# A change to a kernel

A Trainium2 kernel in raw Bass. Each change is traced through the code before it is run; then its result is given, and at the end why.

## The inputs

From the reference program:

~~~python
kernel_name = 'mk_gnn_resnorm_d1_gnn_r8_579c97'
_drawn_inputs = setup_inputs
def setup_inputs(seed: int=0):
    np.random.seed(seed)
    _w = jnp.asarray
    def _rec_inputs():
        import jax
        import jax.numpy as jnp
        _gk = jax.random.key(seed)
        x = -0.0001006 + 1 * jax.random.normal(jax.random.fold_in(_gk, 1), (6250, 96), jnp.float32)
        _s = jax.random.randint(jax.random.fold_in(_gk, 2), (50000,), 0, 6250, jnp.int32)
        _d = jax.random.randint(jax.random.fold_in(_gk, 3), (50000,), 0, 6250, jnp.int32)
        _loop = jnp.arange(6250, dtype=jnp.int32)
        src = jnp.concatenate([_s, _d, _loop])
        dst = jnp.concatenate([_d, _s, _loop])
        _o = jnp.argsort(dst, stable=True)
        src = src[_o]
        dst = dst[_o]
        return (x, src, dst)
    x, src, dst = _rec_inputs()
    def _L0_gnn_setup():
        import jax, jax.numpy as jnp
        import numpy as np
        N_NODES = 6250
        N_EDGES = 100000
        D_MODEL = 96
        HEADS = 4
        key = jax.random.key(seed)
        ks = jax.random.split(key, 6)
        scale = 1.0 / np.sqrt(D_MODEL)
        return {'embeds': jax.random.normal(ks[0], (N_NODES, D_MODEL), dtype=jnp.float32), 'qW': jax.random.normal(ks[1], (D_MODEL, D_MODEL), dtype=jnp.float32) * scale, 'kW': jax.random.normal(ks[2], (D_MODEL, D_MODEL), dtype=jnp.float32) * scale, 'vW': jax.random.normal(ks[3], (D_MODEL, D_MODEL), dtype=jnp.float32) * scale, 'rows': jax.random.randint(ks[4], (N_EDGES,), 0, N_NODES, dtype=jnp.int32), 'cols': jax.random.randint(ks[5], (N_EDGES,), 0, N_NODES, dtype=jnp.int32)}
    _L0_gnn_all = _L0_gnn_setup()
    _L0_gnn_in = {k: v for k, v in _L0_gnn_all.items() if k in ('qW', 'kW', 'vW')}
    del _L0_gnn_all
    return {'x': x, 'src': src, 'dst': dst, 'L0_gnn_qW': _L0_gnn_in['qW'], 'L0_gnn_kW': _L0_gnn_in['kW'], 'L0_gnn_vW': _L0_gnn_in['vW']}
def setup_inputs(seed=0):
    import zlib
    import numpy as np
    out = dict(_drawn_inputs(seed))
    spreads = {}
    factors = {}
    for name, (base, spread) in spreads.items():
        noise = np.random.default_rng([zlib.crc32(name.encode()), seed]).standard_normal(out[name].shape)
        drawn = base * np.exp(spread * noise) if base else spread * noise
        out[name] = jnp.asarray(drawn.astype(out[name].dtype))
    for name, factor in factors.items():
        out[name] = (out[name] * factor).astype(out[name].dtype)
    return out
~~~

## The kernel

This version passes the check below. Parts that the changes do not touch are left out, as marked.

~~~python
import concourse.bass as bass
from concourse import mybir
from contextlib import ExitStack
def gnn(nc, x, src, dst, qW, kW, vW, out):
    f32, i32, u16 = mybir.dt.float32, mybir.dt.int32, mybir.dt.uint16
    f16, bf16 = mybir.dt.float16, mybir.dt.bfloat16
    ALU = mybir.AluOpType
    ACT = mybir.ActivationFunctionType
    AX = mybir.AxisListType
    P = 128
    N, D = x.shape
    E = src.shape[0]
    HEADS = 4
    DH = D // HEADS
    NB = (N + P - 1) // P
    LASTB = N - (NB - 1) * P
    EP, EC = 125, E // 125
    assert EP * EC == E
    RW = D + HEADS
    U = 5
    R = 8
    SU = 10
    KD = 4
    L = 2
    LS = 4
    Y = 6
    GC = [180, 280, 390]
    G = len(GC)
    assert sum(GC) == EC and all(c % SU == 0 for c in GC)
    GT = [-(-((EP * c + NB * (P - 1)) // P) // U) * U for c in GC]
    PATTERN = [(1,) * R, (1,) * R]
    H = SU
    GK = [c // H for c in GC]
    ROUNDS = [[(k, min(k + 10, K)) for k in range(0, K, 10)] for K in GK]
    TV0 = [sum(len(r) for r in ROUNDS[:g]) for g in range(G + 1)]
    KMAX = max(GK)
    C0 = [sum(GC[:g]) for g in range(G + 1)]
    V0 = [c // SU for c in C0]
    B0 = [sum(GT[:g]) // U for g in range(G + 1)]
    T0 = [b * U for b in B0]
    NT, NBT = T0[G], B0[G]
    CMAX, TMAX = max(GC), max(GT)
    assert TMAX + 1 <= 512 and P * TMAX < 1 << 16
    PC = 7
    NPC = NB // PC
    assert NPC * PC == NB
    PLAN = []
    def plan_iters(m, count):
        end = m + count
        looped = min(max(m, R), end)
        reps = max(0, min(end, NBT - L) - looped) // R
        PLAN.append(("iters", m, 0, [None] * (looped - m)))
        PLAN.append(("loop", looped, reps, 0, 0, (0,) * R))
        PLAN.append(("iters", looped + reps * R, 0, [None] * (end - looped - reps * R)))
        return end
    def plan_woven(m, g, pattern):
        v, end = V0[g], V0[g + 1]
        assert m >= R and sum(pattern) % 2 == 0
        PLAN.append(("iters", m, g, [v, v + 1]))
        m, v = m + 2, v + 2
        reps = (end - v) // sum(pattern)
        PLAN.append(("loop", m, reps, g, v, pattern))
        m, v = m + reps * R, v + reps * sum(pattern)
        units = []
        for k in range(2 * R):
            if v <= end:
                units.append(v if pattern[k % R] else None)
                v += pattern[k % R]
        PLAN.append(("iters", m, g, units))
        return m + len(units)
    def plan():
        def rank(g):
            return ([f"mark{i}" for i in range(4)] + [f"tally{r}" for r in range(len(ROUNDS[g]))]
                    + ["pay", "pair0", "pair1", "pair2", "count", "base0", "base1"]
                    + [f"sel{i}" for i in range(7)] + ["table", "tree", "own"])
        project_after = {"mark0": (0,), "count": (1,), "base0": (2, 3), "sel0": (4,), "table": (5, 6)}
        for name in rank(0):
            PLAN.append(("piece", name, 0))
            for i in project_after.get(name, ()):
                PLAN.append(("piece", "project", i))
        PLAN.append(("sort", 0, V0[0], V0[1]))
        PLAN.append(("piece", "unpack", 0))
        m = plan_iters(-L, L)
        for g in range(G - 1):
            end = B0[g + 1] - LS
            pattern = PATTERN[g]
            here = len(PLAN)
            woven = plan_woven(R, g + 1, pattern) - R
            del PLAN[here:]
            spare = end - m - woven
            assert spare > 0
            names = rank(g + 1)
            at = 0
            for k in range(spare):
                m = plan_iters(m, 1)
                to = len(names) * (k + 1) // spare
                for name in names[at:to]:
                    PLAN.append(("piece", name, g + 1))
                at = to
            m = plan_woven(m, g + 1, pattern)
            m = plan_iters(m, end - m)
            PLAN.append(("piece", "unpack", g + 1))
        plan_iters(m, NBT + 2 - m)
    plan()
    kv_dram = nc.dram_tensor("kv_table", [NB * P, 2 * D], f32).ap()
    with ExitStack() as ctx:
        def sb(name, shape, dt):
            return ctx.enter_context(nc.sbuf_tensor(name, shape, dt))
        def pb(name, shape, dt):
            return ctx.enter_context(nc.psum_tensor(name, shape, dt))
        def sem(name):
            return ctx.enter_context(nc.semaphore(name))
        iota_i = sb("iota_i", [P, TMAX + 1], i32)
        iota_f = sb("iota_f", [P, TMAX + 1], f32)
        iota_s = sb("iota_s", [P, P, SU], f16)
        pos_h = sb("pos_h", [EP, GC[0]], f16)
        iota_u = sb("iota_u", [P, NB], u16)
        part_i = sb("part_i", [P, 1], i32)
        part_f = sb("part_f", [P, 1], f32)
        ident_f = sb("ident_f", [P, P], f32)
        iota_t = sb("iota_t", [P, P, U], bf16)
        ident_bf = sb("ident_bf", [P, P], bf16)
        tri_h = sb("tri_h", [P, P], f16)
        ones_h = sb("ones_h", [P, P], f16)
        ident_h = sb("ident_h", [P, P], f16)
        w_all = sb("w_all", [D, 3 * D], f32)
        xlast = sb("xlast", [P, D], f32)
        qt = sb("qt", [P, NB, D], f32)
# ... lines 129 to 136 left out
        pos_t = sb("pos_t", [EP, EC], f32)
        rank_u = sb("rank_u", [EP, CMAX], u16)
        same_u = sb("same_u", [EP, CMAX], u16)
        steps_m = sb("steps_m", [P, NB * CMAX], f16)
        place_m = sb("place_m", [EP, max(14 * CMAX, 6 * P * SU)], u16)
        kst_m = sb("kst_m", [EP, NB * (KMAX + 2)], f16)
        kb_m = sb("kb_m", [EP, NB * (KMAX + 2)], u16)
# ... lines 144 to 146 left out
        step_lo = sb("step_lo", [EP, NB], i32)
        need_i = sb("need_i", [P, NB], i32)
        need = sb("need", [P, NB], f32)
        tend = sb("tend", [P, NB], f32)
        tdiag = sb("tdiag", [P, NB], f32)
        tend_p = sb("tend_p", [P, 1], f32)
        after = sb("after", [P, TMAX], f16)
        firstp = sb("firstp", [P, NB], f32)
        endp = sb("endp", [P, NB], f32)
        LW = P * SU
# ... lines 157 to 160 left out
        theta = steps_m[0:EP, 0:2 * SU * (TMAX + 1)].rearrange("p (i c t) -> p i c t", i=2, c=SU)
        cum_a = sb("cum_a", [P, TMAX + 1], f32)
        cum_b = sb("cum_b", [P, TMAX + 1], f32)
        dif_a = sb("dif_a", [P, TMAX], i32)
        dif_b = iota_i
        dst_s = sb("dst_s", [P, NT], i32)
        loc_s = sb("loc_s", [P, NT], bf16)
        blk_s = sb("blk_s", [1, NT], i32)
        kv = sb("kv", [P, R, U, 2 * D], f32)
        ohb = sb("ohb", [P, 4, P, U], bf16)
        onehT = sb("onehT", [P, 2, U * P], f32)
        oneh = sb("oneh", [P, 2, U, P], f32)
        T1 = GT[0] + 1
        iota_d = oneh[:, :, :, :].rearrange("p i u n -> p (i u n)").bitcast(f16)[:, 0:T1 * KD]
        iota_d = iota_d.rearrange("p (t c) -> p t c", c=KD)
        theta_d = onehT[0:EP, :, :].rearrange("p i n -> p (i n)").bitcast(f16)[:, 0:2 * T1 * KD]
# ... lines 177 to 188 left out
        CH = PC * D
# ... lines 190 to 200 left out
        ps_a = pb("ps_a", [P, 512], f32)
        ps_b = pb("ps_b", [P, 512], f32)
# ... lines 203 to 216 left out
        s_iota = sem("s_iota")
# ... lines 218 to 225 left out
        s_own = sem("s_own")
# ... lines 227 to 231 left out
        s_after = sem("s_after")
        s_tab = sem("s_tab")
        s_blk = sem("s_blk")
        s_pos = sem("s_pos")
        s_lhs = sem("s_lhs")
        s_one_lhs = sem("s_one_lhs")
        s_theta = sem("s_theta")
        s_bin = sem("s_bin")
        s_cum = sem("s_cum")
        s_sorted = sem("s_sorted")
        s_loc = sem("s_loc")
        s_acc0 = sem("s_acc0")
        s_kv = [sem(f"s_kv{i}") for i in range(R)]
        s_oneT = sem("s_oneT")
# ... lines 246 to 266 left out
        def wait(eng, s, v):
            if not (isinstance(v, int) and v <= 0):
                eng.wait_ge(s, v)
# ... lines 270 to 345 left out
            sp.wait_ge(s_out, 16 * (NPC + 1))
        @block.gpsimd
        def _(pool):
            nc.gpsimd.iota(iota_i[:, :], [[1, TMAX + 1]], base=0, channel_multiplier=0).then_inc(s_iota, 1)
            nc.gpsimd.iota(part_i[:, :], [[1, 1]], base=0, channel_multiplier=1).then_inc(s_iota, 1)
            nc.gpsimd.memset(ones_h[:, :], 1.0).then_inc(s_iota, 1)
            nc.gpsimd.memset(xlast[:, :], 0.0).then_inc(s_xpad, 1)
            def copy_q(i):
                pool.wait_ge(s_prjc, PC * (i + 1))
                nc.gpsimd.tensor_copy(qt[:, i * PC:(i + 1) * PC, :], stg[:, i % 3, :, 0:D]).then_inc(s_qi, 1)
            for i in range(NPC):
                copy_q(i)
# ... lines 358 to 388 left out
        def _(pe):
# ... lines 390 to 415 left out
            def tally(g, r):
                C, K = GC[g], GK[g]
                marks = steps_m[0:EP, 0:NB * C].rearrange("p (b c) -> p b c", b=NB)
                a, b = ROUNDS[g][r]
                ps = (ps_a, ps_b)[r % 2]
                if r == 0:
                    pe.wait_ge(s_mark, g + 1)
                    wait(pe, s_cum, g)
                if r >= 2:
                    pe.wait_ge(s_tev, TV0[g] + r - 1)
                for j in range(H):
                    last = nc.tensor.matmul(ps[0:EP, 0:NB * (b - a)], ident_h[0:EP, 0:EP],
                                            marks[:, :, j * K + a:j * K + b], start=j == 0, stop=j == H - 1)
                last.then_inc(s_tally, 1)
# ... lines 430 to 432 left out
                nc.tensor.matmul(ps_a[:, 64:64 + NB], ones_h[0:EP, :], cnt[:, :],
                                 start=True, stop=True).then_inc(s_pre, 1)
            def table(g):
                pe.wait_ge(s_after, g + 1)
                nc.tensor.matmul(ps_a[:, 0:GT[g]], ones_h[:, :], after[:, 0:GT[g]],
                                 start=True, stop=True).then_inc(s_tab, 1)
            def unit(g, v, vm):
                w = GT[g] + 1
                first = isinstance(v, int) and v == V0[g]
                last = isinstance(v, int) and v == V0[g + 1] - 1
                if first:
                    pe.wait_ge(s_blk, g + 1)
                pe.wait_ge(s_lhs, v + 1)
                pe.wait_ge(s_theta, v + 1)
                for j in range(SU):
                    for ps, lhs in ((ps_a, lhs_a), (ps_b, lhs_b)):
                        steps = theta_d[:, vm, :, j] if g == 0 and j < KD else theta[:, vm, j, 0:w]
                        mm = nc.tensor.matmul(ps[:, 0:w], lhs[:, vm, :, j], steps,
                                              start=first and j == 0, stop=last and j == SU - 1)
                mm.then_inc(s_bin, 1)
# ... lines 453 to 482 left out
                    last.then_inc(s_ot, 1)
                if sorts:
                    unit(*sorts)
            follow(pe, tiles, unit, {"project": project, "count": count, "table": table,
                                     **{f"tally{r}": lambda g, r=r: tally(g, r) for r in range(len(ROUNDS[G - 1]))}})
        @block.scalar
        def _(act):
# ... lines 490 to 508 left out
            def unit(g, v, vm, halves=(0, 1)):
                if isinstance(v, int) and v == V0[g]:
                    act.wait_ge(s_pos, g + 1)
                if 0 in halves:
                    wait(act, s_bin, v - 1)
                    act.sem_inc(s_past, 1)
                w = GT[g] + 1
                for j in range(KD if g == 0 else 0, SU):
                    if j * 2 // SU in halves:
                        last = nc.scalar.activation(theta[:, vm, j, 0:w], iota_f[0:EP, 0:w], ACT.Sign, scale=-1.0,
                                                    bias=pos_t[:, bass.ds(v * SU + j, 1)])
                if 1 in halves:
                    last.then_inc(s_theta, 1)
            def tally(g, r):
                K = GK[g]
                a, b = ROUNDS[g][r]
                if r == 0:
                    wait(act, s_pos, g)
                act.wait_ge(s_tally, TV0[g] + r + 1)
                kst = kst_m[:, 0:NB * (K + 2)].rearrange("p (b k) -> p b k", b=NB)
                nc.scalar.activation(kst[:, :, 2 + a:2 + b],
                                     (ps_a, ps_b)[r % 2][0:EP, 0:NB * (b - a)].rearrange("p (b k) -> p b k", b=NB),
                                     ACT.Copy).then_inc(s_tev, 1)
            def unpack(g):
                w = GT[g] + 1
                act.wait_ge(s_bin, V0[g + 1])
                wait(act, s_sorted, g)
                nc.scalar.activation(cum_a[:, 0:w], ps_a[:, 0:w], ACT.Copy)
                nc.scalar.activation(cum_b[:, 0:w], ps_b[:, 0:w], ACT.Copy).then_inc(s_cum, 1)
                act.wait_ge(s_sorted, g + 1)
            def tiles(m, mm, sorts):
                if sorts:
                    unit(*sorts, halves=(0,))
# ... lines 542 to 558 left out
                                         ACT.Copy).then_inc(s_onf, 1)
                if sorts:
                    unit(*sorts, halves=(1,))
            follow(act, tiles, unit, {"project": project, "unpack": unpack,
                                      **{f"tally{r}": lambda g, r=r: tally(g, r) for r in range(len(ROUNDS[G - 1]))}})
            act.wait_ge(s_wv, NBT)
            for i in range(NPC + 2):
# ... lines 566 to 580 left out
        def _(dve):
            own = [0]
            def link(ins):
                own[0] += 1
                ins.then_inc(s_own, 1)
                dve.wait_ge(s_own, own[0])
# ... lines 587 to 595 left out
                                    ALU.is_equal).then_inc(s_const, 1)
            link(nc.vector.tensor_copy(iota_s[:, :, :],
                                       iota_f[:, 0:P].unsqueeze(2).to_broadcast([P, P, SU])))
            link(nc.vector.tensor_copy(iota_d, iota_f[:, 0:T1].unsqueeze(2).to_broadcast([P, T1, KD])))
            dve.wait_ge(s_const, 1)
            def group_views(g):
                C, K = GC[g], GK[g]
                return (C, steps_m[0:EP, 0:NB * C].rearrange("p (b c) -> p b c", b=NB),
                        place_m[:, 0:14 * C].rearrange("p (b c) -> p b c", c=C),
                        kst_m[:, 0:NB * (K + 2)].rearrange("p (b k) -> p b k", b=NB),
                        kb_m[:, 0:NB * (K + 2)].rearrange("p (b k) -> p b k", b=NB))
# ... lines 607 to 633 left out
            def pair(g, i):
                C, K = GC[g], GK[g]
# ... lines 636 to 644 left out
            def count(g):
                K = GK[g]
                _, _, _, kst, _ = group_views(g)
                dve.wait_ge(s_tev, TV0[g + 1])
                link(nc.vector.tensor_reduce(cnt_f[:, :], kst[:, :, 2:K + 2], axis=AX.X, op=ALU.add))
                nc.vector.tensor_copy(cnt[:, :], cnt_f[:, :]).then_inc(s_cnt, 1)
                dve.wait_ge(s_pre, g + 1)
                link(nc.vector.tensor_scalar(need_i[:, :], ps_a[:, 64:64 + NB], float(P - 1), None, ALU.add))
                link(nc.vector.tensor_scalar(need_i[:, :], need_i[:, :], 7, None, ALU.logical_shift_right))
                link(nc.vector.tensor_copy(need[:, :], need_i[:, :]))
                link(nc.vector.tensor_tensor_scan(tend[:, :], need[:, :], need[:, :], 0.0, ALU.add, ALU.max))
                link(nc.vector.tensor_tensor(tdiag[:, :], tend[:, :], ident_f[:, 0:NB], ALU.mult))
                link(nc.vector.tensor_reduce(tend_p[:, :], tdiag[:, :], axis=AX.X, op=ALU.add))
                link(nc.vector.tensor_tensor(need[:, :], tend[:, :], need[:, :], ALU.subtract))
                link(nc.vector.scalar_tensor_tensor(firstp[:, :], need[:, :], float(P), ps_a[:, 0:NB],
                                                    ALU.mult, ALU.add))
                nc.vector.tensor_scalar(after[:, 0:GT[g]], iota_f[:, 0:GT[g]], tend_p[:, 0:1], None,
                                        ALU.is_ge).then_inc(s_after, 1)
                link(nc.vector.tensor_tensor(endp[0:EP, :], firstp[0:EP, :], cnt_f[:, :], ALU.add))
                nc.vector.tensor_copy(step_i[:, 0:1], firstp[0:EP, 0:1])
                link(nc.vector.tensor_tensor(step_i[:, 1:NB], firstp[0:EP, 1:NB], endp[0:EP, 0:NB - 1],
                                             ALU.subtract))
                link(nc.vector.tensor_scalar(step_lo[:, :], step_i[:, :], 1023, None, ALU.bitwise_and))
                nc.vector.tensor_copy(kst[:, :, 1], step_lo[:, :])
                link(nc.vector.tensor_tensor(kst[:, :, 0], step_i[:, :], step_lo[:, :], ALU.subtract))
            def table(g):
                dve.wait_ge(s_tab, g + 1)
                nc.vector.tensor_scalar(blk_s[0:1, T0[g]:T0[g + 1]], ps_a[0:1, 0:GT[g]], float(NB - P),
                                        float(NB - 1), ALU.add, ALU.min).then_inc(s_blk, 1)
            def base(g, i):
                K = GK[g]
                n = 4 if K > 20 else 2
                for q in range(n * i // 2, n * (i + 1) // 2):
                    b0, b1 = NB * q // n, NB * (q + 1) // n
                    a, b = b0 * (K + 2), b1 * (K + 2)
                    link(nc.vector.tensor_tensor_scan(kb_m[:, a:b], kst_m[:, a:b], kst_m[:, a:b],
                                                      0.0 if b0 == 0 else endp[0:EP, b0 - 1:b0], ALU.add, ALU.max))
# ... lines 682 to 707 left out
            def unit(g, v, vm, between=lambda i: None):
                wait(dve, s_bin, v - 1)
                cols = bass.ds(v * SU, SU)
                def spread(a):
                    return a[:, cols].unsqueeze(1).to_broadcast([EP, P, SU])
                if g == 0:
                    nc.vector.tensor_tensor(theta_d[:, vm, :, :], iota_d[0:EP, :, :],
                                            pos_h[:, cols].unsqueeze(1).to_broadcast([EP, T1, SU])[:, :, 0:KD],
                                            ALU.is_le)
                wait(dve, s_lhs, v - 1)
                nc.vector.tensor_tensor(lhs_1[:, vm, :, :], iota_s[0:EP, :, :], spread(pos_p),
                                        ALU.is_equal).then_inc(s_one_lhs, 1)
                between(0)
                dve.wait_ge(s_one_lhs, v + 1)
                nc.vector.tensor_tensor(lhs_a[:, vm, :, :], lhs_1[:, vm, :, :], spread(pay_a), ALU.mult)
                between(1)
                nc.vector.tensor_tensor(lhs_b[:, vm, :, :], lhs_1[:, vm, :, :], spread(pay_b),
                                        ALU.mult).then_inc(s_lhs, 1)
            def unpack(g):
                T, t0 = GT[g], T0[g]
                dve.wait_ge(s_cum, g + 1)
                link(nc.vector.tensor_tensor(dif_a[:, 0:T], cum_a[:, 0:T], cum_a[:, 1:T + 1], ALU.subtract))
                link(nc.vector.tensor_scalar(dif_b[:, 0:T], dif_a[:, 0:T], 4, None, ALU.logical_shift_right))
                nc.vector.tensor_scalar(cum_a[:, 0:T], dif_b[:, 0:T], 0.0, part_f[:, 0:1], ALU.is_equal, ALU.mult)
                link(nc.vector.tensor_copy(loc_s[:, t0:t0 + T], dif_b[:, 0:T]))
                link(nc.vector.tensor_scalar(dif_a[:, 0:T], dif_a[:, 0:T], 14, 9, ALU.bitwise_and,
                                             ALU.logical_shift_left))
                nc.vector.tensor_tensor(dif_b[:, 0:T], cum_b[:, 0:T], cum_b[:, 1:T + 1],
                                        ALU.subtract).then_inc(s_loc, 1)
                dve.wait_ge(s_loc, g + 1)
                link(nc.vector.tensor_scalar(dif_b[:, 0:T], dif_b[:, 0:T], 1, None, ALU.logical_shift_right))
                link(nc.vector.tensor_tensor(dif_a[:, 0:T], dif_a[:, 0:T], dif_b[:, 0:T], ALU.bitwise_or))
                nc.vector.tensor_tensor(dst_s[:, t0:t0 + T], dif_a[:, 0:T], cum_a[:, 0:T],
                                        ALU.add).then_inc(s_sorted, 1)
                dve.wait_ge(s_sorted, g + 1)
                if g == 0:
                    dve.wait_ge(s_acc0, 1)
            def tiles(m, mm, sorts):
                def add_up(u):
                    n, nm = m - 2, (mm - 2) % R
                    if there(n):
                        wait(dve, s_acc, n * U + u)
                        at = acc[:, bass.ds(blks[u], 1), :].rearrange("p a d -> p (a d)")
                        nc.vector.tensor_tensor(at, at, ps_r[nm % 2][:, u * RW:(u + 1) * RW],
                                                ALU.add).then_inc(s_acc, 1)
# ... lines 753 to 793 left out
                else:
                    add_up(3)
                    add_up(4)
            follow(dve, tiles, unit, {"count": count, "table": table, "own": own_position, "unpack": unpack, "pay": pay,
                                      **{f"mark{i}": lambda g, i=i: mark(g, i) for i in range(4)},
                                      **{f"pair{i}": lambda g, i=i: pair(g, i) for i in range(3)},
                                      **{f"base{i}": lambda g, i=i: base(g, i) for i in range(2)},
# ... lines 801 to 833 left out
_INS = ['x', 'src', 'dst', 'L0_gnn_qW', 'L0_gnn_kW', 'L0_gnn_vW']
_OUTS = [((6250, 96), 'float32')]
def kernel(**inputs):
# ... lines 837 to 842 left out
    for name in _INS:
        a = _np.ascontiguousarray(inputs[name])
        arrays[f"in_{name}_dram"] = a
        args.append(nc.dram_tensor(f"in_{name}_dram", a.shape, _mybir.dt.from_np(a.dtype), kind="ExternalInput").ap())
    for i, (shape, dtype) in enumerate(_OUTS):
        dt = _mybir.dt.from_np(_np.dtype(dtype))
        args.append(nc.dram_tensor(f"out_{i}_dram", shape, dt, kind="ExternalOutput").ap())
# ... lines 850 to 854 left out
~~~

## The check

Each version is built for the chip and then run in the instruction-level simulator with its race detector on. The run must end, and the outputs must be finite and agree with the reference within bounds. A version can fail by a data race, a semaphore race, a deadlock, NaN or inf, wrong values, a read of memory that it has not written, or a refusal by the build. The simulator fills memory that was never written with NaN and refuses most reads of bytes that still belong to an earlier tile. The race detector takes semaphore waits and drains, with what follows from them, as order. Queue order serves between TensorE's matmuls and transposes, except in the row-tile case below; on another engine it does not order a compute instruction's write after an earlier compute instruction's read, whatever the distance. It also counts as data races, when nothing orders them, two engines on one PSUM bank and 32-partition quadrant, reads included; two matmuls from different row tiles of one tiling mode into one bank and quadrant; and two Pool instructions in which different Q7 cores both read or both write the same 16 partitions, the cores being counted from each operand's start partition. A wait on an engine's compute instruction covers its earlier compute instructions. Most reads of SBUF or PSUM bytes last written under another tensor's name are refused, padding included.

## Change 1, to the kernel above

~~~diff
--- before.py
+++ after.py
@@ -24,11 +24,24 @@
     L = 2
     LS = 4
     Y = 6
-    GC = [180, 280, 390]
+    GC = [180, 150, 170, 190, 160]
     G = len(GC)
     assert sum(GC) == EC and all(c % SU == 0 for c in GC)
-    GT = [-(-((EP * c + NB * (P - 1)) // P) // U) * U for c in GC]
-    PATTERN = [(1,) * R, (1,) * R]
+    PAD = NB * (P - 1)
+    TS, GT, left = [], [], 0
+    for g, c in enumerate(GC):
+        held = EP * c + left
+        TS.append((EP * c + min(left, PAD) + PAD) // P)
+        if g < G - 1:
+            GT.append((held - PAD) // P // U * U)
+            left = held - P * GT[g]
+        else:
+            GT.append(-(-((held + PAD) // P) // U) * U)
+    XC = PAD // P + U
+    GW = [t + XC for t in GT[:-1]] + GT[-1:]
+    NCH = -(-max(TS) // P)
+    IW = P * NCH + 1
+    assert XC <= min(GT) and max(GW) <= 3 * P and NCH <= 4
     H = SU
     GK = [c // H for c in GC]
     ROUNDS = [[(k, min(k + 10, K)) for k in range(0, K, 10)] for K in GK]
@@ -39,8 +52,8 @@
     B0 = [sum(GT[:g]) // U for g in range(G + 1)]
     T0 = [b * U for b in B0]
     NT, NBT = T0[G], B0[G]
-    CMAX, TMAX = max(GC), max(GT)
-    assert TMAX + 1 <= 512 and P * TMAX < 1 << 16
+    CMAX, TMAX = max(GC), max(TS)
+    assert TMAX + 1 <= 512 and P * TMAX < 1 << 16 and IW >= max(GW)
     PC = 7
     NPC = NB // PC
     assert NPC * PC == NB
@@ -53,43 +66,37 @@
         PLAN.append(("loop", looped, reps, 0, 0, (0,) * R))
         PLAN.append(("iters", looped + reps * R, 0, [None] * (end - looped - reps * R)))
         return end
-    def plan_woven(m, g, pattern):
+    def plan_woven(m, g):
         v, end = V0[g], V0[g + 1]
-        assert m >= R and sum(pattern) % 2 == 0
-        PLAN.append(("iters", m, g, [v, v + 1]))
-        m, v = m + 2, v + 2
-        reps = (end - v) // sum(pattern)
-        PLAN.append(("loop", m, reps, g, v, pattern))
-        m, v = m + reps * R, v + reps * sum(pattern)
-        units = []
-        for k in range(2 * R):
-            if v <= end:
-                units.append(v if pattern[k % R] else None)
-                v += pattern[k % R]
-        PLAN.append(("iters", m, g, units))
-        return m + len(units)
+        n = max(2, R - m)
+        PLAN.append(("iters", m, g, list(range(v, min(v + n, end + 1)))))
+        m, v = m + min(n, end + 1 - v), v + min(n, end + 1 - v)
+        reps = max(0, end - v) // R
+        PLAN.append(("loop", m, reps, g, v, (1,) * R))
+        m, v = m + reps * R, v + reps * R
+        PLAN.append(("iters", m, g, list(range(v, end + 1))))
+        return m + end + 1 - v
     def plan():
         def rank(g):
             return ([f"mark{i}" for i in range(4)] + [f"tally{r}" for r in range(len(ROUNDS[g]))]
-                    + ["pay", "pair0", "pair1", "pair2", "count", "base0", "base1"]
+                    + ["pay", "pair0", "pair1", "pair2", "count", "base0", "base1", "bounds"]
                     + [f"sel{i}" for i in range(7)] + ["table", "tree", "own"])
         project_after = {"mark0": (0,), "count": (1,), "base0": (2, 3), "sel0": (4,), "table": (5, 6)}
         for name in rank(0):
             PLAN.append(("piece", name, 0))
             for i in project_after.get(name, ()):
                 PLAN.append(("piece", "project", i))
-        PLAN.append(("sort", 0, V0[0], V0[1]))
-        PLAN.append(("piece", "unpack", 0))
-        m = plan_iters(-L, L)
+        PLAN.append(("sort", 0, V0[0], V0[0] + 2))
+        PLAN.append(("piece", "choose", 0))
+        PLAN.append(("sort", 0, V0[0] + 2, V0[1]))
+        for name in ("differ", "turn", "pick"):
+            PLAN.append(("piece", name, 0))
+        m = -L
         for g in range(G - 1):
             end = B0[g + 1] - LS
-            pattern = PATTERN[g]
-            here = len(PLAN)
-            woven = plan_woven(R, g + 1, pattern) - R
-            del PLAN[here:]
-            spare = end - m - woven
-            assert spare > 0
-            names = rank(g + 1)
+            spare = end - 3 - (V0[g + 2] - V0[g + 1] + 1) - m
+            assert spare > 2
+            names = rank(g + 1) + ["choose"]
             at = 0
             for k in range(spare):
                 m = plan_iters(m, 1)
@@ -97,9 +104,11 @@
                 for name in names[at:to]:
                     PLAN.append(("piece", name, g + 1))
                 at = to
-            m = plan_woven(m, g + 1, pattern)
-            m = plan_iters(m, end - m)
-            PLAN.append(("piece", "unpack", g + 1))
+            m = plan_woven(m, g + 1)
+            for name in ("differ", "turn", "pick"):
+                m = plan_iters(m, 1)
+                PLAN.append(("piece", name, g + 1))
+            assert m == end
         plan_iters(m, NBT + 2 - m)
     plan()
     kv_dram = nc.dram_tensor("kv_table", [NB * P, 2 * D], f32).ap()
@@ -110,8 +119,8 @@
             return ctx.enter_context(nc.psum_tensor(name, shape, dt))
         def sem(name):
             return ctx.enter_context(nc.semaphore(name))
-        iota_i = sb("iota_i", [P, TMAX + 1], i32)
-        iota_f = sb("iota_f", [P, TMAX + 1], f32)
+        iota_i = sb("iota_i", [P, IW], i32)
+        iota_f = sb("iota_f", [P, IW], f32)
         iota_s = sb("iota_s", [P, P, SU], f16)
         pos_h = sb("pos_h", [EP, GC[0]], f16)
         iota_u = sb("iota_u", [P, NB], u16)
@@ -122,6 +131,11 @@
         ident_bf = sb("ident_bf", [P, P], bf16)
         tri_h = sb("tri_h", [P, P], f16)
         ones_h = sb("ones_h", [P, P], f16)
+        last_p = sb("last_p", [P, 1], f32)
+        weigh_h = sb("weigh_h", [P, P], f16)
+        rows_f = sb("rows_f", [P, 4], f32)
+        times_f = sb("times_f", [P, 4], f32)
+        plus_f = sb("plus_f", [P, 4], f32)
         ident_h = sb("ident_h", [P, P], f16)
         w_all = sb("w_all", [D, 3 * D], f32)
         xlast = sb("xlast", [P, D], f32)
@@ -137,7 +151,7 @@
         pos_t = sb("pos_t", [EP, EC], f32)
         rank_u = sb("rank_u", [EP, CMAX], u16)
         same_u = sb("same_u", [EP, CMAX], u16)
-        steps_m = sb("steps_m", [P, NB * CMAX], f16)
+        steps_m = sb("steps_m", [P, max(NB * CMAX, 2 * NPC * PC * D)], f16)
         place_m = sb("place_m", [EP, max(14 * CMAX, 6 * P * SU)], u16)
         kst_m = sb("kst_m", [EP, NB * (KMAX + 2)], f16)
         kb_m = sb("kb_m", [EP, NB * (KMAX + 2)], u16)
@@ -147,10 +161,28 @@
         step_lo = sb("step_lo", [EP, NB], i32)
         need_i = sb("need_i", [P, NB], i32)
         need = sb("need", [P, NB], f32)
-        tend = sb("tend", [P, NB], f32)
-        tdiag = sb("tdiag", [P, NB], f32)
-        tend_p = sb("tend_p", [P, 1], f32)
-        after = sb("after", [P, TMAX], f16)
+        whole_i = sb("whole_i", [P, NB], i32)
+        whole = sb("whole", [P, NB], f32)
+        rest_i = sb("rest_i", [P, NB], i32)
+        rest = sb("rest", [P, NB], f32)
+        ends = sb("ends", [P, 4, NB], f32)
+        diag = sb("diag", [P, 4, NB], f32)
+        end_p = sb("end_p", [P, 4], f32)
+        wend_p = sb("wend_p", [P, 1], f32)
+        extra = sb("extra", [P, 1], f32)
+        coef = sb("coef", [NB, 4], f16)
+        after = sb("after", [NB, IW], f16)
+        wafter = sb("wafter", [NB, max(GW)], f16)
+        where = sb("where", [P, NCH], f32)
+        whose = sb("whose", [P, NCH], f32)
+        choice = sb("choice", [P, NCH, max(GW)], f16)
+        broken = sb("broken", [P, NCH, NB], f16)
+        goes_on = sb("goes_on", [NB, P * NCH], f16)
+        dif = sb("dif", [P, 2, P * NCH], f16)
+        turned = sb("turned", [P, 2, NCH, P], f16)
+        part = sb("part", [NB, 2, P], f16)
+        over = sb("over", [P, 2, XC], f16)
+        over_b = sb("over_b", [1, XC], f16)
         firstp = sb("firstp", [P, NB], f32)
         endp = sb("endp", [P, NB], f32)
         LW = P * SU
@@ -161,8 +193,9 @@
         theta = steps_m[0:EP, 0:2 * SU * (TMAX + 1)].rearrange("p (i c t) -> p i c t", i=2, c=SU)
         cum_a = sb("cum_a", [P, TMAX + 1], f32)
         cum_b = sb("cum_b", [P, TMAX + 1], f32)
-        dif_a = sb("dif_a", [P, TMAX], i32)
-        dif_b = iota_i
+        bits_a = sb("bits_a", [P, max(GT)], i32)
+        bits_b = sb("bits_b", [P, max(GT)], i32)
+        spread_f = cum_a
         dst_s = sb("dst_s", [P, NT], i32)
         loc_s = sb("loc_s", [P, NT], bf16)
         blk_s = sb("blk_s", [1, NT], i32)
@@ -170,7 +203,7 @@
         ohb = sb("ohb", [P, 4, P, U], bf16)
         onehT = sb("onehT", [P, 2, U * P], f32)
         oneh = sb("oneh", [P, 2, U, P], f32)
-        T1 = GT[0] + 1
+        T1 = TS[0] + 1
         iota_d = oneh[:, :, :, :].rearrange("p i u n -> p (i u n)").bitcast(f16)[:, 0:T1 * KD]
         iota_d = iota_d.rearrange("p (t c) -> p t c", c=KD)
         theta_d = onehT[0:EP, :, :].rearrange("p i n -> p (i n)").bitcast(f16)[:, 0:2 * T1 * KD]
@@ -237,9 +270,15 @@
         s_one_lhs = sem("s_one_lhs")
         s_theta = sem("s_theta")
         s_bin = sem("s_bin")
+        s_dif = sem("s_dif")
+        s_turn = sem("s_turn")
+        s_turned = sem("s_turned")
+        s_pick = sem("s_pick")
+        s_choose = sem("s_choose")
+        s_part = sem("s_part")
+        s_zero = sem("s_zero")
         s_cum = sem("s_cum")
         s_sorted = sem("s_sorted")
-        s_loc = sem("s_loc")
         s_acc0 = sem("s_acc0")
         s_kv = [sem(f"s_kv{i}") for i in range(R)]
         s_oneT = sem("s_oneT")
@@ -346,10 +385,11 @@
             sp.wait_ge(s_out, 16 * (NPC + 1))
         @block.gpsimd
         def _(pool):
-            nc.gpsimd.iota(iota_i[:, :], [[1, TMAX + 1]], base=0, channel_multiplier=0).then_inc(s_iota, 1)
+            nc.gpsimd.iota(iota_i[:, :], [[1, IW]], base=0, channel_multiplier=0).then_inc(s_iota, 1)
             nc.gpsimd.iota(part_i[:, :], [[1, 1]], base=0, channel_multiplier=1).then_inc(s_iota, 1)
             nc.gpsimd.memset(ones_h[:, :], 1.0).then_inc(s_iota, 1)
             nc.gpsimd.memset(xlast[:, :], 0.0).then_inc(s_xpad, 1)
+            nc.gpsimd.memset(dif[:, :, :], 0.0).then_inc(s_zero, 1)
             def copy_q(i):
                 pool.wait_ge(s_prjc, PC * (i + 1))
                 nc.gpsimd.tensor_copy(qt[:, i * PC:(i + 1) * PC, :], stg[:, i % 3, :, 0:D]).then_inc(s_qi, 1)
@@ -420,7 +460,7 @@
                 ps = (ps_a, ps_b)[r % 2]
                 if r == 0:
                     pe.wait_ge(s_mark, g + 1)
-                    wait(pe, s_cum, g)
+                    wait(pe, s_sorted, g)
                 if r >= 2:
                     pe.wait_ge(s_tev, TV0[g] + r - 1)
                 for j in range(H):
@@ -433,11 +473,45 @@
                 nc.tensor.matmul(ps_a[:, 64:64 + NB], ones_h[0:EP, :], cnt[:, :],
                                  start=True, stop=True).then_inc(s_pre, 1)
             def table(g):
+                w = GW[g]
                 pe.wait_ge(s_after, g + 1)
-                nc.tensor.matmul(ps_a[:, 0:GT[g]], ones_h[:, :], after[:, 0:GT[g]],
-                                 start=True, stop=True).then_inc(s_tab, 1)
+                nc.tensor.matmul(ps_a[:, 0:w], weigh_h[0:NB, :], wafter[:, 0:w], start=True, stop=g == 0)
+                if g:
+                    nc.tensor.matmul(ps_a[:, 0:XC], ones_h[0:1, :], over_b[0:1, :], start=False, stop=True)
+                for k in range(NCH):
+                    for i in range(2):
+                        last = nc.tensor.matmul(ps_a[:, 480 + 2 * k:482 + 2 * k], after[:, k * P + i:(k + 1) * P + i],
+                                                coef[:, 2 * i:2 * i + 2], start=i == 0, stop=i == 1)
+                last.then_inc(s_tab, 1)
+            def turn(g):
+                pe.wait_ge(s_dif, g + 1)
+                pe.wait_ge(s_choose, g + 1)
+                wait(pe, s_part, g)
+                for i, ps in enumerate((ps_a, ps_b)):
+                    for k in range(NCH):
+                        to = ps[:, k * P:(k + 1) * P]
+                        last = nc.tensor.matmul(to, dif[:, i, k * P:(k + 1) * P], ident_h[:, :],
+                                                start=True, stop=g == 0)
+                        if g:
+                            last = nc.tensor.matmul(to, goes_on[:, k * P:(k + 1) * P], part[:, i, :],
+                                                    start=False, stop=True)
+                last.then_inc(s_turn, 1)
+            def pick(g):
+                pe.wait_ge(s_turned, g + 1)
+                w, parts = GW[g], [(k, min(P, TS[g] - k * P)) for k in range(-(-TS[g] // P))]
+                for i, ps in enumerate((ps_a, ps_b)):
+                    for k, n in parts:
+                        last = nc.tensor.matmul(ps[:, 0:w], turned[0:n, i, k, :], choice[0:n, k, 0:w],
+                                                start=k == 0, stop=g == 0 and k == len(parts) - 1)
+                    if g:
+                        last = nc.tensor.matmul(ps[:, 0:XC], ident_h[:, :], over[:, i, :], start=False, stop=True)
+                    if g < G - 1:
+                        for k, n in parts:
+                            last = nc.tensor.matmul(ps[0:NB, 3 * P:4 * P], broken[0:n, k, :], turned[0:n, i, k, :],
+                                                    start=k == 0, stop=k == len(parts) - 1)
+                last.then_inc(s_pick, 1)
             def unit(g, v, vm):
-                w = GT[g] + 1
+                w = TS[g] + 1
                 first = isinstance(v, int) and v == V0[g]
                 last = isinstance(v, int) and v == V0[g + 1] - 1
                 if first:
@@ -483,7 +557,7 @@
                     last.then_inc(s_ot, 1)
                 if sorts:
                     unit(*sorts)
-            follow(pe, tiles, unit, {"project": project, "count": count, "table": table,
+            follow(pe, tiles, unit, {"project": project, "count": count, "table": table, "turn": turn, "pick": pick,
                                      **{f"tally{r}": lambda g, r=r: tally(g, r) for r in range(len(ROUNDS[G - 1]))}})
         @block.scalar
         def _(act):
@@ -512,7 +586,7 @@
                 if 0 in halves:
                     wait(act, s_bin, v - 1)
                     act.sem_inc(s_past, 1)
-                w = GT[g] + 1
+                w = TS[g] + 1
                 for j in range(KD if g == 0 else 0, SU):
                     if j * 2 // SU in halves:
                         last = nc.scalar.activation(theta[:, vm, j, 0:w], iota_f[0:EP, 0:w], ACT.Sign, scale=-1.0,
@@ -529,13 +603,19 @@
                 nc.scalar.activation(kst[:, :, 2 + a:2 + b],
                                      (ps_a, ps_b)[r % 2][0:EP, 0:NB * (b - a)].rearrange("p (b k) -> p b k", b=NB),
                                      ACT.Copy).then_inc(s_tev, 1)
-            def unpack(g):
-                w = GT[g] + 1
+            def differ(g):
+                w = TS[g] + 1
                 act.wait_ge(s_bin, V0[g + 1])
                 wait(act, s_sorted, g)
-                nc.scalar.activation(cum_a[:, 0:w], ps_a[:, 0:w], ACT.Copy)
+                nc.scalar.activation(cum_a[:, 0:w], ps_a[:, 0:w], ACT.Copy).then_inc(s_cum, 1)
                 nc.scalar.activation(cum_b[:, 0:w], ps_b[:, 0:w], ACT.Copy).then_inc(s_cum, 1)
-                act.wait_ge(s_sorted, g + 1)
+            def turn(g):
+                act.wait_ge(s_turn, g + 1)
+                wait(act, s_pick, g)
+                for i, ps in enumerate((ps_a, ps_b)):
+                    last = nc.scalar.activation(turned[:, i, :, :],
+                                                ps[:, 0:P * NCH].rearrange("p (k n) -> p k n", n=P), ACT.Copy)
+                last.then_inc(s_turned, 1)
             def tiles(m, mm, sorts):
                 if sorts:
                     unit(*sorts, halves=(0,))
@@ -559,7 +639,7 @@
                                          ACT.Copy).then_inc(s_onf, 1)
                 if sorts:
                     unit(*sorts, halves=(1,))
-            follow(act, tiles, unit, {"project": project, "unpack": unpack,
+            follow(act, tiles, unit, {"project": project, "differ": differ, "turn": turn,
                                       **{f"tally{r}": lambda g, r=r: tally(g, r) for r in range(len(ROUNDS[G - 1]))}})
             act.wait_ge(s_wv, NBT)
             for i in range(NPC + 2):
@@ -596,6 +676,14 @@
                                     ALU.is_equal).then_inc(s_const, 1)
             link(nc.vector.tensor_copy(iota_s[:, :, :],
                                        iota_f[:, 0:P].unsqueeze(2).to_broadcast([P, P, SU])))
+            link(nc.vector.tensor_scalar(last_p[:, :], part_f[:, :], float(NB - 1), float(-NB), ALU.is_equal, ALU.mult))
+            for k in range(NCH):
+                nc.vector.tensor_scalar(rows_f[:, k:k + 1], part_f[:, :], float(k * P), None, ALU.add)
+            for k, (a, b) in enumerate(((P * 8 - 1, 0), (-P * 8, 1), (-P * 8, 0), (P * 8, 0))):
+                nc.vector.tensor_scalar(times_f[:, k:k + 1], part_f[:, :], 0.0, float(a), ALU.mult, ALU.add)
+                nc.vector.tensor_scalar(plus_f[:, k:k + 1], part_f[:, :], 0.0, float(b), ALU.mult, ALU.add)
+            link(nc.vector.tensor_scalar(last_p[:, :], last_p[:, :], 1.0, None, ALU.add))
+            nc.vector.tensor_scalar(weigh_h[:, :], ones_h[:, :], last_p[:, 0:1], None, ALU.mult)
             link(nc.vector.tensor_copy(iota_d, iota_f[:, 0:T1].unsqueeze(2).to_broadcast([P, T1, KD])))
             dve.wait_ge(s_const, 1)
             def group_views(g):
@@ -649,17 +737,21 @@
                 link(nc.vector.tensor_reduce(cnt_f[:, :], kst[:, :, 2:K + 2], axis=AX.X, op=ALU.add))
                 nc.vector.tensor_copy(cnt[:, :], cnt_f[:, :]).then_inc(s_cnt, 1)
                 dve.wait_ge(s_pre, g + 1)
-                link(nc.vector.tensor_scalar(need_i[:, :], ps_a[:, 64:64 + NB], float(P - 1), None, ALU.add))
+                tend, start = ends[:, 0, :], ends[:, 1, :]
+                if g:
+                    link(nc.vector.scalar_tensor_tensor(need_i[:, :], ps_a[:, 64:64 + NB], float(P - 1), rest[:, :],
+                                                        ALU.add, ALU.add))
+                else:
+                    link(nc.vector.tensor_scalar(need_i[:, :], ps_a[:, 64:64 + NB], float(P - 1), None, ALU.add))
+                nc.vector.tensor_scalar(rest_i[:, :], need_i[:, :], float(P - 1), None, ALU.subtract)
                 link(nc.vector.tensor_scalar(need_i[:, :], need_i[:, :], 7, None, ALU.logical_shift_right))
                 link(nc.vector.tensor_copy(need[:, :], need_i[:, :]))
-                link(nc.vector.tensor_tensor_scan(tend[:, :], need[:, :], need[:, :], 0.0, ALU.add, ALU.max))
-                link(nc.vector.tensor_tensor(tdiag[:, :], tend[:, :], ident_f[:, 0:NB], ALU.mult))
-                link(nc.vector.tensor_reduce(tend_p[:, :], tdiag[:, :], axis=AX.X, op=ALU.add))
-                link(nc.vector.tensor_tensor(need[:, :], tend[:, :], need[:, :], ALU.subtract))
-                link(nc.vector.scalar_tensor_tensor(firstp[:, :], need[:, :], float(P), ps_a[:, 0:NB],
+                link(nc.vector.tensor_tensor_scan(tend, need[:, :], need[:, :], 0.0, ALU.add, ALU.max))
+                link(nc.vector.tensor_tensor(start, tend, need[:, :], ALU.subtract))
+                link(nc.vector.scalar_tensor_tensor(firstp[:, :], start, float(P), ps_a[:, 0:NB],
                                                     ALU.mult, ALU.add))
-                nc.vector.tensor_scalar(after[:, 0:GT[g]], iota_f[:, 0:GT[g]], tend_p[:, 0:1], None,
-                                        ALU.is_ge).then_inc(s_after, 1)
+                if g:
+                    link(nc.vector.tensor_tensor(firstp[:, :], firstp[:, :], rest[:, :], ALU.add))
                 link(nc.vector.tensor_tensor(endp[0:EP, :], firstp[0:EP, :], cnt_f[:, :], ALU.add))
                 nc.vector.tensor_copy(step_i[:, 0:1], firstp[0:EP, 0:1])
                 link(nc.vector.tensor_tensor(step_i[:, 1:NB], firstp[0:EP, 1:NB], endp[0:EP, 0:NB - 1],
@@ -667,10 +759,58 @@
                 link(nc.vector.tensor_scalar(step_lo[:, :], step_i[:, :], 1023, None, ALU.bitwise_and))
                 nc.vector.tensor_copy(kst[:, :, 1], step_lo[:, :])
                 link(nc.vector.tensor_tensor(kst[:, :, 0], step_i[:, :], step_lo[:, :], ALU.subtract))
+            def bounds(g):
+                tend, wend, bits = ends[:, 0, :], ends[:, 2, :], ends[:, 3, :]
+                if g < G - 1:
+                    link(nc.vector.tensor_scalar(whole_i[:, :], rest_i[:, :], 7, None, ALU.logical_shift_right))
+                    link(nc.vector.tensor_scalar(rest_i[:, :], rest_i[:, :], P - 1, None, ALU.bitwise_and))
+                    link(nc.vector.tensor_copy(whole[:, :], whole_i[:, :]))
+                    link(nc.vector.tensor_copy(rest[:, :], rest_i[:, :]))
+                    link(nc.vector.tensor_tensor_scan(wend, whole[:, :], whole[:, :], 0.0, ALU.add, ALU.max))
+                    link(nc.vector.tensor_tensor(bits, need[:, :], whole[:, :], ALU.subtract))
+                else:
+                    link(nc.vector.tensor_copy(wend, tend))
+                    link(nc.vector.tensor_scalar(bits, need[:, :], 0.0, None, ALU.mult))
+                link(nc.vector.tensor_tensor(diag[:, :, :], ends[:, :, :],
+                                             ident_f[:, 0:NB].unsqueeze(1).to_broadcast([P, 4, NB]), ALU.mult))
+                link(nc.vector.tensor_reduce(end_p[:, :], diag[:, :, :], axis=AX.X, op=ALU.add))
+                upto = end_p[0:NB, 2:3]
+                if g:
+                    link(nc.vector.tensor_tensor(wend_p[:, :], end_p[:, 2:3], extra[:, :], ALU.add))
+                    upto = wend_p[0:NB, 0:1]
+                nc.vector.scalar_tensor_tensor(coef[:, :], times_f[0:NB, :], end_p[0:NB, 3:4], plus_f[0:NB, :],
+                                               ALU.mult, ALU.add)
+                nc.vector.tensor_scalar(after[:, :], iota_f[0:NB, :], end_p[0:NB, 0:1], None, ALU.is_ge)
+                nc.vector.tensor_scalar(wafter[:, 0:GW[g]], iota_f[0:NB, 0:GW[g]], upto, None,
+                                        ALU.is_ge).then_inc(s_after, 1)
             def table(g):
                 dve.wait_ge(s_tab, g + 1)
-                nc.vector.tensor_scalar(blk_s[0:1, T0[g]:T0[g + 1]], ps_a[0:1, 0:GT[g]], float(NB - P),
-                                        float(NB - 1), ALU.add, ALU.min).then_inc(s_blk, 1)
+                to = ps_a[:, 480:480 + 2 * NCH].rearrange("p (k i) -> p k i", i=2)
+                nc.vector.tensor_copy(blk_s[0:1, T0[g]:T0[g + 1]], ps_a[0:1, 0:GT[g]])
+                if g < G - 1:
+                    nc.vector.tensor_copy(over_b[0:1, :], ps_a[0:1, GT[g]:GW[g]])
+                if g:
+                    link(nc.vector.scalar_tensor_tensor(where[:, :], to[:, :, 0], extra[:, 0:1], rows_f[:, 0:NCH],
+                                                        ALU.add, ALU.add))
+                else:
+                    link(nc.vector.tensor_tensor(where[:, :], to[:, :, 0], rows_f[:, 0:NCH], ALU.add))
+                wlast = ends[:, 2, NB - 1:NB]
+                if g == 0:
+                    nc.vector.tensor_scalar(extra[:, :], wlast, float(-GT[g]), None, ALU.add)
+                elif g < G - 1:
+                    nc.vector.scalar_tensor_tensor(extra[:, :], wlast, float(-GT[g]), extra[:, :], ALU.add, ALU.add)
+                nc.vector.tensor_scalar(whose[:, :], to[:, :, 1], float(-P * 8), None, ALU.add).then_inc(s_blk, 1)
+                dve.wait_ge(s_blk, g + 1)
+            def choose(g):
+                for k in range(-(-TS[g] // P)):
+                    nc.vector.tensor_scalar(choice[:, k, 0:GW[g]], iota_f[:, 0:GW[g]], where[:, k:k + 1], None,
+                                            ALU.is_equal)
+                    if g < G - 1:
+                        nc.vector.tensor_scalar(broken[:, k, :], iota_f[:, 0:NB], whose[:, k:k + 1], None,
+                                                ALU.is_equal)
+                last = nc.vector.tensor_scalar(goes_on[:, :], iota_f[0:NB, 0:P * NCH], end_p[0:NB, 1:2], None,
+                                               ALU.is_equal)
+                last.then_inc(s_choose, 1)
             def base(g, i):
                 K = GK[g]
                 n = 4 if K > 20 else 2
@@ -723,22 +863,36 @@
                 between(1)
                 nc.vector.tensor_tensor(lhs_b[:, vm, :, :], lhs_1[:, vm, :, :], spread(pay_b),
                                         ALU.mult).then_inc(s_lhs, 1)
-            def unpack(g):
+            def differ(g):
+                T = TS[g]
+                if g == 0:
+                    dve.wait_ge(s_zero, 1)
+                for i, cum in enumerate((cum_a, cum_b)):
+                    dve.wait_ge(s_cum, 2 * g + i + 1)
+                    last = nc.vector.tensor_tensor(dif[:, i, 0:T], cum[:, 0:T], cum[:, 1:T + 1], ALU.subtract)
+                last.then_inc(s_dif, 1)
+                dve.wait_ge(s_dif, g + 1)
+            def pick(g):
                 T, t0 = GT[g], T0[g]
-                dve.wait_ge(s_cum, g + 1)
-                link(nc.vector.tensor_tensor(dif_a[:, 0:T], cum_a[:, 0:T], cum_a[:, 1:T + 1], ALU.subtract))
-                link(nc.vector.tensor_scalar(dif_b[:, 0:T], dif_a[:, 0:T], 4, None, ALU.logical_shift_right))
-                nc.vector.tensor_scalar(cum_a[:, 0:T], dif_b[:, 0:T], 0.0, part_f[:, 0:1], ALU.is_equal, ALU.mult)
-                link(nc.vector.tensor_copy(loc_s[:, t0:t0 + T], dif_b[:, 0:T]))
-                link(nc.vector.tensor_scalar(dif_a[:, 0:T], dif_a[:, 0:T], 14, 9, ALU.bitwise_and,
-                                             ALU.logical_shift_left))
-                nc.vector.tensor_tensor(dif_b[:, 0:T], cum_b[:, 0:T], cum_b[:, 1:T + 1],
-                                        ALU.subtract).then_inc(s_loc, 1)
-                dve.wait_ge(s_loc, g + 1)
-                link(nc.vector.tensor_scalar(dif_b[:, 0:T], dif_b[:, 0:T], 1, None, ALU.logical_shift_right))
-                link(nc.vector.tensor_tensor(dif_a[:, 0:T], dif_a[:, 0:T], dif_b[:, 0:T], ALU.bitwise_or))
-                nc.vector.tensor_tensor(dst_s[:, t0:t0 + T], dif_a[:, 0:T], cum_a[:, 0:T],
-                                        ALU.add).then_inc(s_sorted, 1)
+                to = loc_s[:, t0:t0 + T]
+                a, b, pad = bits_a[:, 0:T], bits_b[:, 0:T], spread_f[:, 0:T]
+                dve.wait_ge(s_pick, g + 1)
+                nc.vector.tensor_copy(b, ps_b[:, 0:T])
+                link(nc.vector.tensor_copy(a, ps_a[:, 0:T]))
+                link(nc.vector.tensor_scalar(b, b, 1, None, ALU.logical_shift_right))
+                at = iota_i[:, 0:T]
+                link(nc.vector.tensor_scalar(at, a, 4, None, ALU.logical_shift_right))
+                nc.vector.tensor_scalar(pad, at, 0.0, part_f[:, 0:1], ALU.is_equal, ALU.mult)
+                nc.vector.tensor_copy(to, at)
+                link(nc.vector.tensor_scalar(a, a, 14, 9, ALU.bitwise_and, ALU.logical_shift_left))
+                link(nc.vector.tensor_tensor(a, a, b, ALU.bitwise_or))
+                nc.vector.tensor_tensor(dst_s[:, t0:t0 + T], a, pad, ALU.add).then_inc(s_sorted, 1)
+                if g < G - 1:
+                    for i, ps in enumerate((ps_a, ps_b)):
+                        nc.vector.tensor_copy(over[:, i, :], ps[:, T:GW[g]])
+                        last = nc.vector.tensor_copy(part[:, i, :], ps[0:NB, 3 * P:4 * P])
+                    last.then_inc(s_part, 1)
+                    dve.wait_ge(s_part, g + 1)
                 dve.wait_ge(s_sorted, g + 1)
                 if g == 0:
                     dve.wait_ge(s_acc0, 1)
@@ -794,7 +948,8 @@
                 else:
                     add_up(3)
                     add_up(4)
-            follow(dve, tiles, unit, {"count": count, "table": table, "own": own_position, "unpack": unpack, "pay": pay,
+            follow(dve, tiles, unit, {"count": count, "table": table, "own": own_position, "pay": pay,
+                                      "bounds": bounds, "choose": choose, "differ": differ, "pick": pick,
                                       **{f"mark{i}": lambda g, i=i: mark(g, i) for i in range(4)},
                                       **{f"pair{i}": lambda g, i=i: pair(g, i) for i in range(3)},
                                       **{f"base{i}": lambda g, i=i: base(g, i) for i in range(2)},
~~~

### Trace

1. Hunks, in the diff's order.
 - GC goes to five groups; TS, XC, GW, NCH and IW are new, GT is computed another way, PATTERN goes.
 - The plan gets `bounds`, `choose`, `differ`, `turn`, `pick`; group 0's sort is split.
 - Buffers: the iotas take IW columns; weigh_h, rows_f, times_f, plus_f and the rest_i, ends, coef, choice, turned, part and over families are added; steps_m is resized; dif_a and dif_b become bits_a, bits_b and iota_i.
 - Semaphores: seven are added, s_loc removed; s_cum counts two per group.
 - Pool: dif memset. PE: table rewritten, turn and pick added (ps_a, ps_b). ACT: differ, turn.
 - DVE: constants, count, bounds, table, choose, differ, pick.

2. Shapes. PAD = 49·127 = 6223.
 - Group 0: held 22500, TS = 28723//128 = 224, GT = 125, left 6500.
 - Group 1: TS 243, GT 145, left 6690. Group 2: TS 263, GT 165, left 6820. Group 3: TS 282, GT 190, left 6250. Group 4: TS 253, GT 255.
 - XC = 53, GW = [178,198,218,243,255], NCH = 3, IW = 385, TMAX = 282, NBT = 176.
 
 Every assert holds: 255 ≤ 384, 36096 < 65536, 385 ≥ 255.

3. Does the plan close? B0 = 0,25,54,87,125,176; V0 = 0,18,33,50,69,85.
 - First trip: m = −2, end 21, spare = 21−3−16+2 = 4, so m = 2. In `plan_woven(2,1)` n = 6: units 18..23, one loop 24..31, then 32,33, m = 18; three more give 21.
 - Middle trip: m = 50, end 83, spare 10, 20 woven, 3 more, 83.
 - Last: m = 83, end 121, spare 18, 17 woven, 3 more, 121.
 
 `assert m == end` holds each time. The split of group 0's sort rests on sort_stretch, which is left out.

4. Constants. last_p is 1 except −48 on row 48. times_f and plus_f are finite. weigh_h carries no link, but PE reads it after s_after, an increment of a later DVE instruction. Nothing here is read before it is written.

5. PE table. `after[:, k * P + i:(k + 1) * P + i]` at k = 2, i = 1 ends at column 385 = IW. Output columns 480..485 lie apart from 0..254. A later `start` in the bank clears bits, not data, as the Trainium skill's PSUM page states; the sum in 0:w is already complete by then. The values: `to0` gives −(broken tiles before t), and −1024 on a broken tile; `to1` gives the block plus 1024 on a broken tile. Both are integers that f16 coefficients hold. The arithmetic agrees with `where` and `whose`.

6. Could turn or pick use stale dif columns? In group 4 TS = 253, while columns 253..281 hold group 3's data. pick limits n with `min(P, TS[g] - k * P)`, so k = 1 takes 125 rows and the stale rows stay out. All operands start at partition 0, so the row tiles do not differ in position. In pick the `over` matmul accumulates before the `broken` matmul's `start` clears the bits; no accumulation into 0:w follows.

7. PSUM handovers. PE turn waits s_dif, which follows DVE's waits for both s_cum increments, so the ACT reads are over. PE pick waits s_turned. DVE pick increments s_sorted before it reads PSUM for `over` and `part`, and the next tally waits s_sorted; is that too early? tally also waits `s_mark, g + 1`. mark is a DVE piece, planned after pick, and pick ends its PSUM reads with `dve.wait_ge(s_part, g + 1)`. The body of mark is partly left out; on the plan order this is closed.

8. Removed waits. ACT's `act.wait_ge(s_sorted, g + 1)` goes. cum_a is rewritten only after `wait(act, s_sorted, g)`, and pick's last read of pad (cum_a) carries s_sorted. ACT still waits s_turn, which lies behind all units of the group. No exposed cum_a write appears.

9. DVE count, neighbour by neighbour. The new lines:
`nc.vector.tensor_scalar(rest_i[:, :], need_i[:, :], float(P - 1), None, ALU.subtract)`
then
`link(nc.vector.tensor_scalar(need_i[:, :], need_i[:, :], 7, None, ALU.logical_shift_right))`.
The first reads all of need_i, [128, 49] int32, with no increment and no wait. The second overwrites the same bytes. Is there a wait between? `link` issues its instruction first, then `dve.wait_ge(s_own, own[0])`; that wait comes after the shift. The link before the pair covers the write of need_i, not the rest_i read. So the shift's write follows an earlier DVE read with only queue order between, which the check does not take as order on VectorE. The old code had no second reader: the linked add was followed directly by the shift. The skill's VectorE page likewise warns that the per-op DRAIN is not a data-visibility fence. This occurs in group 0's count, straight-line code that every run meets.

10. Do other unlinked neighbours repeat it?
 - pick: `pad` and `to` read `at`, and the next linked shift writes `a`, whose reader `at` was linked. Later writes sit behind links.
 - table: `where` is linked before extra is written.
 - bounds: coef, after and wafter are written once; PE's former reads lie behind s_tab.
 - choose: where and end_p are rewritten only after many later links.
 
 None of these has the fault of step 9.

11. Operands: the new scalar_tensor_tensor takes one PSUM input, ps_a, with rest in SBUF; shifts act on int32. The f16 values in `dif`, `turned`, `part` and `over` reach at most 2062 and are even, hence exact. No build refusal follows from the printed lines.

12. Weighing. The plan, shapes, PSUM order and carry arithmetic hold as far as printed. The need_i write after the unlinked rest_i read is certain on every schedule and comes in group 0, before any output. A data race on need_i is the expected first report.

Verdict before the run: it fails with a data race (chance of passing: 8 in 100).

### Result

The version passed the check.

## Why change 1 passed

A near version failed with a data race:

~~~text
RaceCondition: Single-core race (core 0)
READ(last_p) without proper synchronization with prior op WRITE(last_p) which is DVE instruction #10, but this READ is only synchronized with DVE instructions through #9.
Prior Instruction I-16334 : DVE TensorScalarPtr wait:S[s_own]>=2 out=[dt.float32@last_p_set:[[1, 128], [1, 1]]] in=[dt.float32@part_f_set:[[1, 128], [1, 1]], 48, -49] op0=AluOpType.is_equal reverse0=False op1=AluOpType.mult reverse1=False apply_transpose=False is_tensor_scalar_addr=False is_scalar_tensor_tensor=False is_tensor_tensor_scan=False negate_second_output=False 
[cut]
~~~

From that version to this one:

~~~diff
--- before.py
+++ after.py
@@ -677,5 +677,5 @@
             link(nc.vector.tensor_copy(iota_s[:, :, :],
                                        iota_f[:, 0:P].unsqueeze(2).to_broadcast([P, P, SU])))
-            nc.vector.tensor_scalar(last_p[:, :], part_f[:, :], float(NB - 1), float(-NB), ALU.is_equal, ALU.mult)
+            link(nc.vector.tensor_scalar(last_p[:, :], part_f[:, :], float(NB - 1), float(-NB), ALU.is_equal, ALU.mult))
             for k in range(NCH):
                 nc.vector.tensor_scalar(rows_f[:, k:k + 1], part_f[:, :], float(k * P), None, ALU.add)
~~~

The place where the near version broke is the new constant block. `last_p` is written, then read by `link(nc.vector.tensor_scalar(last_p[:, :], last_p[:, :], 1.0, None, ALU.add))`. Between them stand eleven unlinked instructions, three on `rows_f` and eight on `times_f` and `plus_f`, and none of them waits.

The line that keeps it right is `link(nc.vector.tensor_scalar(last_p[:, :], part_f[:, :], float(NB - 1), float(-NB), ALU.is_equal, ALU.mult))`, since `link` waits on `s_own` right after issue. The second `link` covers the read of `last_p` by `weigh_h`.

The near version lacks only the first link. Its message says the read of `last_p` follows the write, "DVE instruction #10", but is synchronized only through #9. The deciding rule comes from the check and the message: a VectorE read after a VectorE write of the same bytes needs a wait or an explicit drain, whatever compute instructions stand between.

The Trainium skill's VectorE page also asks for order, yet reports on trn2 that one intervening DVE op removed the staleness it measured. The message is stricter; the near version on a chip is not run.

The `need_i` pair that was forecast drew no report. Likely the detector lets the shift's own read of `need_i` stand for the earlier read; nothing printed confirms that.

The trace in hindsight. Step 9 went wrong. It saw correctly that `nc.vector.tensor_scalar(rest_i[:, :], need_i[:, :], float(P - 1), None, ALU.subtract)` has no wait before the in-place shift of `need_i`, and that the stated rule does not let queue order cover a write after a read. Step 12 carried this on: it called the pair certain on every schedule and expected a data race on `need_i` as the first report, and the verdict rests on that. It did not weigh that the shift itself reads the same bytes.

It also leaned on the skill's DRAIN warning, which concerns a read after a write. For this direction the skill describes VectorE as strict FIFO, so the skill does not support an earlier read overtaken by a later write; only the check's stated rule spoke for a report.

Step 4 is not false, but it passed over the place where the near version fails. It gave the values of `last_p` and discussed `weigh_h`, without asking what orders the two accesses of `last_p`. The printed `link` on the first line answers that.

Step 11's "at most 2062 and are even" is stated without a line that shows it. The counts in steps 2 and 3 recount correctly, and steps 6 to 8 stand.

To carry over. When a change adds a chain of VectorE constants, check that each value read again has a wait that covers its write, or an explicit drain, between the write and that read, however many instructions lie between. Keep that read-after-write case apart from a later write over bytes already read on the same engine: the check's rule names that case too, yet the `need_i` pair drew no report, and nothing printed shows why.
